# A change to a kernel

A Trainium2 kernel in Tile for eight cores. Each change is traced through the code before it is run; then its result is given, and at the end why.

## The inputs

From the reference program:

~~~python
kernel_name = 'mk_seq_postln_d1_jaxref_r8_e4ae38'
~~~

The reference program's inputs, by name, type and shape, before any split over the cores:

~~~text
L0_attn_hidden_states: bfloat16 [1, 1024, 512]
L0_attn_w_in: bfloat16 [1284, 512]
L0_attn_conv_w: bfloat16 [768, 4]
L0_attn_conv_b: bfloat16 [768]
L0_attn_A_log: bfloat16 [4]
L0_attn_D: bfloat16 [4]
L0_attn_dt_bias: bfloat16 [4]
L0_attn_w_out: bfloat16 [512, 512]
L0_attn_ln1_w: bfloat16 [512]
L0_attn_ln2_w: bfloat16 [512]
L0_attn_gate_w: bfloat16 [1792, 512]
L0_attn_up_w: bfloat16 [1792, 512]
L0_attn_down_w: bfloat16 [512, 1792]
L0_ffn_W_gate: bfloat16 [1376, 512]
L0_ffn_W_up: bfloat16 [1376, 512]
L0_ffn_W_down: bfloat16 [512, 1376]
~~~

## The kernel

This version passes the check below. Lines that stand in the diff are not repeated here, as marked.

~~~python
import numpy as np
from concourse import bass, mybir
AF = mybir.ActivationFunctionType
OP = mybir.AluOpType
BF = mybir.dt.bfloat16
F32 = mybir.dt.float32
ET = mybir.EngineType
EPS = 1e-5
MESH = ("core_a", "core_b", "hbm")
F1, F2 = 1792, 1376
N1, N2 = F1 // 4, F2 // 4
def input_shard_spec():
    rows = (MESH, None)
    quad = (("core_b", "hbm"), "core_a")
    return {
        "L0_attn_gate_w": quad,
        "L0_attn_up_w": quad,
        "L0_attn_down_w": rows,
        "L0_attn_w_out": quad,
        "L0_ffn_W_gate": quad,
        "L0_ffn_W_up": quad,
        "L0_ffn_W_down": rows,
    }
def rank_table():
    tab = np.zeros((8, 128, 64), np.float32)
    for r in range(8):
        t = tab[r, :, :56].reshape(128, 7, 8)
        for j in range(7):
            for k in range(8):
                t[:, j, k] = 1.0 if j < k < r else 0.0
            tab[r, :, 56 + j] = 0.0 if j < r else -30000.0
        tab[r, :, 63] = 1.0 if r else 0.0
    return tab
A1, A2 = 256, 192
B1, B2 = N1 - A1, N2 - A2
def blocks(na, nb):
    out = [(0, i, 128) for i in range(0, 4 * na, 128)]
    return out + [(1, i, min(128, 4 * nb - i)) for i in range(0, 4 * nb, 128)]
BLK1, BLK2 = blocks(A1, B1), blocks(A2, B2)
NA1, NA2 = 4 * A1 // 128, 4 * A2 // 128
GRP1 = [[0, 1, 2, 3], [4, 5, 6, 7], [8, 9, 10, 11], [12, 13]]
GRP2 = [[0, 1, 2], [3, 4, 5], [6, 7, 8], [9, 10]]
def kernel(tc, ins, outs):
    nc = tc.nc
    V, A, G, T = nc.vector, nc.scalar, nc.gpsimd, nc.tensor
    x = ins["L0_attn_hidden_states"][0]
    w_in = ins["L0_attn_w_in"]
    tab_d = nc.inline_tensor(rank_table(), name="rank_tab")
    with tc.sbuf_pool(name="sb", bufs=1) as P, tc.psum_pool(name="ps", bufs=1) as PS, \
            tc.manual_schedule(engines={ET.PE, ET.Activation, ET.DVE, ET.Pool}):
        t = lambda shape, dt, name: P.tile(shape, dt, name=name)
        bank = [PS.tile([128, 512], F32, name=f"bank{i}") for i in range(8)]
        flat = lambda ap: ap.rearrange("p a b -> p (a b)")
        xt = t([128, 512], BF, "xt")
        xh = t([4, 512], BF, "xh")
        wdt = t([4, 512], BF, "wdt")
        wx = t([128, 4, 256], BF, "wx")
        wc = t([128, 4, 512], BF, "wc")
        wz = t([128, 4, 512], BF, "wz")
        cw = t([128, 6, 4], BF, "cw")
        gs_ = t([112, 4, 256], BF, "gs_")
        us_ = t([112, 4, 256], BF, "us_")
        os_ = t([128, 256], BF, "os_")
        ds_ = t([64, F1], BF, "ds_")
        Gs_ = t([86, 4, 256], BF, "Gs_")
        Us_ = t([86, 4, 256], BF, "Us_")
        Ds_ = t([64, F2], BF, "Ds_")
# ... lines 68 to 74 stand in the diff
        col = lambda n: ins[n].rearrange("(k p) -> p k", p=128)
        A.preload_act_table_set("natural_log_exp_and_others")
        apid = nc.scalar.partition_id()
        A.dma_start(out=xt[:], in_=x[bass.ds(apid * 128, 128), :])
        A.dma_start(out=xh[:], in_=x[bass.ds(((apid + 7) % 8) * 128 + 124, 4), :])
        A.dma_start(out=tabt[:], in_=tab_d[bass.ds(apid, 1)].rearrange("o p f -> (o p) f"))
        q = nc.sync
        q.dma_start(out=cw[:], in_=ins["L0_attn_conv_w"].rearrange("(b p) j -> p b j", p=128))
# ... lines 83 to 95 stand in the diff
        halfb = t([128, 128], BF, "halfb")
        Ub = t([128, 128], BF, "Ub")
        Lb = t([128, 128], BF, "Lb")
        Lf = t([128, 128], F32, "Lf")
        idb = t([128, 128], BF, "idb")
        idf = t([128, 128], F32, "idf")
        idh = t([128, 128], BF, "idh")
        eps = t([128, 1], F32, "eps")
        nhalf = t([128, 1], F32, "nhalf")
# ... lines 105 to 124 stand in the diff
        def rows_T(src, n, b):
            q = n // 4
            pt = bank[b][:].bitcast(BF)[:, 0:2 * n].rearrange("p (k f) -> p k f", k=2)
            for j in range(4):
                for k in range(2):
                    T.transpose(pt[:, k, j * q:(j + 1) * q], src[:, j, k * 128:(k + 1) * 128], idb[0:q, 0:q])
            return pt
# ... lines 132 to 138 stand in the diff
        sdB = t([128, 14 - NA1, 64], BF, "sdB")
        sFA = t([128, 4, A2], BF, "sFA")
        sFB = t([128, 4, B2], BF, "sFB")
# ... lines 142 to 148 stand in the diff
        gdB = t([128, 8, 14 - NA1, 64], BF, "gdB")
        gFA = t([128, 4, 8, A2], BF, "gFA")
        gFB = t([128, 4, 8, B2], BF, "gFB")
        gDA = t([128, 8, NA2, 64], BF, "gDA")
        gDB = t([128, 8, 11 - NA2, 64], BF, "gDB")
        SA = t([128, 8, 512], BF, "SA")
        fin = t([128, 512], BF, "fin")
        finA = SA
        junk = t([128, 512], BF, "junk")
        junk2 = t([4, 512], BF, "junk2")
        ss1 = t([128, 2], F32, "ss1")
        r1 = t([128, 2], F32, "r1")
        ln1f = t([128, 4], F32, "ln1f")
        ln2f = t([128, 4], F32, "ln2f")
        cwf = t([128, 6, 4], F32, "cwf")
        diag = t([128, 6, 4, 128], BF, "diag")
        def dg(eng, b, js=range(4)):
            for j in js:
                if eng is V:
                    V.tensor_scalar(out=diag[:, b, j], in0=idh[:], scalar1=cwf[:, b, j:j + 1], scalar2=None, op0=OP.mult)
                elif eng is A:
                    A.mul(out=diag[:, b, j], in_=idh[:], mul=cwf[:, b, j:j + 1])
                else:
                    G.tensor_tensor(out=diag[:, b, j], in0=idh[:], in1=cw[:, b, j:j + 1].to_broadcast([128, 128]), op=OP.mult)
        V.memset(ss1[:], 512.0)
        heat(9)
        V.tensor_copy(out=cwf[:], in_=cw[:])
        dg(V, 2)
        dg(A, 4, (0, 1))
        V.tensor_copy(out=ln1f[:], in_=ln1[:])
        A.activation(out=junk[:], in_=xt[:], func=AF.Square, accum_out=ss1[:, 0:1])
        V.scalar_tensor_tensor(out=junk2[:], in0=xh[:], scalar=1.0, in1=xh[:], op0=OP.mult, op1=OP.mult, accum_out=ss1[0:4, 1:2])
        A.activation(out=r1[:], in_=ss1[:], func=AF.Ln, scale=1.0 / 512, bias=eps[:])
        A.activation(out=r1[:], in_=r1[:], func=AF.Exp, scale=-0.5)
        dg(V, 3, (0, 1))
        xn = t([128, 512], BF, "xn")
        xhn = t([4, 512], BF, "xhn")
        V.tensor_scalar(out=xn[:], in0=xt[:], scalar1=r1[:, 0:1], scalar2=None, op0=OP.mult)
        V.tensor_scalar(out=xhn[:], in0=xh[:], scalar1=r1[0:4, 1:2], scalar2=mask[0:4], op0=OP.mult, op1=OP.mult)
        dg(G, 0)
# ... lines 189 to 194 stand in the diff
        pg = rows_T(gs_, N1, 0)
        heat(2)
        wdtT = t([128, 4, 4], BF, "wdtT")
        A.copy(out=flat(wdtT[:]), in_=wdtp)
        xpa, xpb = (bank[b][:, 0:132].bitcast(BF).rearrange("p (k c) -> p k c", k=2) for b in (2, 6))
        xp = [xpa[:, 0], xpa[:, 1], xpb[:, 0], xpb[:, 1]]
        for k in range(4):
            T.transpose(xp[k][:, 4:132], xn[:, k * 128:(k + 1) * 128], idb[:])
        for k in range(4):
# ... lines 204 to 209 stand in the diff
            A.mul(out=xnT[:, k], in_=xp[k], mul=ln1f[:, k:k + 1])
        dg(V, 3, (2,))
        dtv = t([128, 4], F32, "dtv")
        e1 = t([128, 4], F32, "e1")
        a = t([128, 4], F32, "a")
        eA = t([128, 4], F32, "eA")
        dt = t([128, 4], F32, "dt")
        ahi = t([128, 4], BF, "ahi")
        alo = t([128, 4], BF, "alo")
        u = t([128, 6, 132], BF, "u")
        xbc = t([128, 6, 128], BF, "xbc")
        th = t([128, 6, 128], F32, "th")
        px = bank[4][:, 0:396].rearrange("p (b c) -> p b c", b=3)
        pC = bank[5][:, 0:396].rearrange("p (b c) -> p b c", b=3)
        cx = bank[6][:, 0:256].rearrange("p (b c) -> p b c", b=2)
        cC = bank[7][:].rearrange("p (b c) -> p b c", b=4)
        def proj(dst, w, b, rhs, first):
            for k in range(4):
                T.matmul(dst, lhsT=w[:, k, b * 128:(b + 1) * 128], rhs=rhs[:, k], start=(first and k == 0), stop=(k == 3), skip_group_check=True)
        def conv(dst, b, first):
            T.matmul(dst, lhsT=cb[:, b * 128:(b + 1) * 128], rhs=halfr, start=first, stop=False, skip_group_check=True)
            for j in range(4):
                T.matmul(dst, lhsT=diag[:, b, j], rhs=u[:, b, 1 + j:129 + j], start=False, stop=(j == 3), skip_group_check=True)
        pdt = bank[3][:, 0:4]
        A.activation(out=eA[:], in_=hv[:, 1], func=AF.Exp)
        for k in range(4):
            T.matmul(pdt, lhsT=xnT[:, k, 4:132], rhs=wdtT[:, k], start=(k == 0), stop=(k == 3))
        proj(px[:, 0], wx, 0, xnT, True)
        proj(px[:, 1], wx, 1, xnT, False)
        V.tensor_tensor(out=dtv[:], in0=pdt, in1=hv[:, 0], op=OP.add)
        V.scalar_tensor_tensor(out=e1[:], in0=dtv[:], scalar=-1.0, in1=dtv[:], op0=OP.mult, op1=OP.min)
        A.activation(out=e1[:], in_=e1[:], func=AF.Exp)
        A.activation(out=e1[:], in_=e1[:], func=AF.Ln, bias=1.0)
        A.preload_act_table_set("exp_and_others")
        V.tensor_copy(out=u[:, 0:2], in_=px[:, 0:2])
        V.scalar_tensor_tensor(out=dt[:], in0=dtv[:], scalar=0.0, in1=e1[:], op0=OP.max, op1=OP.add)
        V.scalar_tensor_tensor(out=a[:], in0=dt[:], scalar=-1.0, in1=eA[:], op0=OP.mult, op1=OP.mult)
        for b in range(3):
            proj(pC[:, b], wc, b, xnT, b == 0)
        conv(cx[:, 0], 0, True)
        pde, pae = bank[3][:, 8:12], bank[3][:, 16:20]
        T.matmul(pde, lhsT=Lf[:], rhs=a[:], start=True, stop=True)
        T.matmul(pae, lhsT=onesf[:], rhs=a[:], start=True, stop=True)
        conv(cx[:, 1], 1, False)
        proj(px[:, 2], wc, 3, xnT, True)
        V.tensor_copy(out=ahi[:], in_=a[:])
        V.tensor_tensor(out=alo[:], in0=a[:], in1=ahi[:], op=OP.subtract)
        V.tensor_copy(out=u[:, 2:5], in_=pC)
# ... lines 258 to 297 stand in the diff
        X, Bt = XB[:, 0:128], XB[:, 128:256]
        Xw = t([128, 4, 128], BF, "Xw")
        for h in range(4):
            if h == 3:
                A.mul(out=Xw[:, h], in_=X, mul=dde[:, h:h + 1])
            else:
                V.tensor_scalar(out=Xw[:, h], in0=X, scalar1=dde[:, h:h + 1], scalar2=None, op0=OP.mult)
        A.activation(out=flat(th[:, 2:6]), in_=bank[7][:], func=AF.Tanh)
        pS = [bank[1], bank[4]]
        T.matmul(pS[0][:, 0:256], lhsT=Bt, rhs=flat(Xw[:, 0:2]), start=True, stop=True)
# ... lines 308 to 315 stand in the diff
        T.matmul(pcs[:], lhsT=onesb[:], rhs=flat(UA[:, 1]), start=False, stop=True)
# ... lines 317 to 340 stand in the diff
        for h in range(4):
            V.tensor_tensor(out=gm[:, h], in0=tab3, in1=ae[:, :, h].unsqueeze(1).to_broadcast([128, 7, 8]), op=OP.mult)
        gsum = t([128, 4, 7], F32, "gsum")
# ... lines 344 to 354 stand in the diff
                A.mul(out=CE[:, h, j], in_=CE0[:, h], mul=Gj[:, h, j:j + 1])
# ... lines 356 to 375 stand in the diff
            while m:
                n = min(m, w - f0 % w)
# ... lines 378 to 411 stand in the diff
        V.tensor_tensor(out=hT[:, 0:2], in0=bank[2][:, 0:256].rearrange("p (k f) -> p k f", k=2), in1=ln2[:, 0:2].unsqueeze(2).to_broadcast([128, 2, 128]), op=OP.mult)
        ss2 = t([128, 1], F32, "ss2")
        A.activation(out=junk[:], in_=acc[:], func=AF.Square, accum_out=ss2[:])
        names = []
        def rstd(out, src, scale):
            tmp = t([128, 1], F32, f"rs{len(names)}")
            names.append(0)
            V.tensor_scalar(out=tmp[:], in0=src, scalar1=scale, scalar2=EPS, op0=OP.mult, op1=OP.add)
            G.tensor_tensor(out=out, in0=tmp[:], in1=nhalf[:], op=OP.pow)
        def spread(r, b, name):
            dgr = t([128, 128], F32, name + "d")
            o = t([128, 128], F32, name)
            V.tensor_scalar(out=dgr[:], in0=idf[:], scalar1=r, scalar2=None, op0=OP.mult)
            yield
            T.matmul(bank[b][:, 0:128], lhsT=onesf[:], rhs=dgr[:], start=True, stop=True, skip_group_check=True)
            V.tensor_copy(out=o[:], in_=bank[b][:, 0:128])
            yield o
        def slot(wa, wb, o):
            v = [w[:, o:o + 2].rearrange("p k (a g) f -> p k a (g f)", a=2) for w in (wa, wb)]
            return lambda k, part, f0, m: v[part][:, k % 2, k // 2, f0:f0 + m]
        def glu(raw, nraw, norm, blks, groups, wg, wu, wd, acc, name, first, hooks):
            nb = len(blks)
            pairs = [(0, 1), (3, 4), (6, 7)]
            gts = []
            st = {}
            def down(gi):
                grp, gt = gts[gi]
                for i, f in enumerate(grp):
                    m = blks[f][2]
                    T.matmul(acc, lhsT=gt[0:m, i], rhs=wd(f, m), start=(first and f == 0), stop=(f == nb - 1), skip_group_check=True)
            def mm(gi):
                grp = groups[gi]
                pg, pu = (bank[b] for b in pairs[gi % 3])
                src = raw if gi < nraw else st["norm"]
                for w, pp in ((wg, pg), (wu, pu)):
                    for i, f in enumerate(grp):
                        m = blks[f][2]
                        for k in range(4):
                            T.matmul(pp[0:m, i * 128:(i + 1) * 128], lhsT=w(k, *blks[f]), rhs=src[:, k], start=(i == 0 and k == 0), stop=(k == 3), skip_group_check=True)
            def act(gi):
                grp = groups[gi]
                n = len(grp)
                pg, pu = (bank[b] for b in pairs[gi % 3])
                sg = t([128, 512], BF, f"{name}sg{gi}")
                gt = t([128, 4, 128], BF, f"{name}gt{gi}")
                gf = flat(gt[:])
                m = blks[grp[-1]][2]
                spans = [(0, n, 128)] if m == 128 else [(0, n - 1, 128), (n - 1, n, m)]
                for i0, i1, m in spans:
                    cs = slice(i0 * 128, i1 * 128)
                    if gi < nraw:
                        rB = st["rB"][0:m].unsqueeze(1).to_broadcast([m, i1 - i0, 128])
                        v = lambda ap: ap[0:m, cs].rearrange("p (k f) -> p k f", f=128)
                        gn = t([128, 512], BF, f"{name}gn{gi}")
                        sr = t([128, 512], BF, f"{name}sr{gi}")
                        V.tensor_tensor(out=v(gn), in0=v(pg), in1=rB, op=OP.mult)
                        A.activation(out=sg[0:m, cs], in_=gn[0:m, cs], func=AF.Silu)
                        G.tensor_tensor(out=v(sr), in0=v(sg), in1=rB, op=OP.mult)
                        V.tensor_tensor(out=gf[0:m, cs], in0=pu[0:m, cs], in1=sr[0:m, cs], op=OP.mult)
                    else:
                        A.activation(out=sg[0:m, cs], in_=pg[0:m, cs], func=AF.Silu)
                        V.tensor_tensor(out=gf[0:m, cs], in0=pu[0:m, cs], in1=sg[0:m, cs], op=OP.mult)
# ... lines 474 to 480 stand in the diff
                if gi >= 2:
                    if gi >= 3:
                        down(gi - 3)
                mm(gi)
                if gi in hooks:
                    hooks[gi]()
                if gi >= nraw:
# ... lines 488 to 525 stand in the diff
            r = t([128, 1], F32, name + "r")
            V.bn_stats(out=bs[:], in_=src)
# ... lines 528 to 563 stand in the diff
        with tc.collective(replica_groups=[list(range(8))], shared_outs=[finA[:]], sems=1) as cc:
            cc.remote_dma_broadcast_einops(finA[:], fin[:], remote_sem=cc.sems[0], repeat="R p f -> S p R f")
            cc.wait_inc(cc.sems[0], 16, acquire=[finA[:]])
        nc.sync.dma_start(out=outs[0][0].rearrange("(r p) d -> p r d", p=128), in_=finA[:])
~~~

## The check

Each version is built for the chip and then run in the instruction-level simulator with its race detector on. The run must end, and the outputs must be finite and agree with the reference within bounds. A version can fail by a data race, a semaphore race, a deadlock, NaN or inf, wrong values, a read of memory that it has not written, or a refusal by the build. The simulator fills memory that was never written with NaN and refuses most reads of bytes that still belong to an earlier tile. Tile gives a tile its slot at its first write; tiles of one tag take their slots in the order in which the code first writes them, while other ready work may be reordered; a deadlock over slots is found when the kernel is built.

## Change 1, to the kernel above

~~~diff
--- before.py
+++ after.py
@@ -68,7 +68,7 @@
         Dp_ = t([64, F2], BF, "Dp_")
         ln1 = t([128, 4], BF, "ln1")
         ln2 = t([128, 4], BF, "ln2")
-        cb = t([1, 768], BF, "cb")
+        cb = t([128, 768], BF, "cb")
         hv = t([128, 3, 4], BF, "hv")
         tabt = t([128, 64], F32, "tabt")
         row = lambda n: ins[n].rearrange("(o h) -> o h", o=1)
@@ -83,13 +83,14 @@
         q.dma_start(out=wdt[:], in_=w_in[1280:1284, :])
         q.dma_start_transpose(out=wx[:], in_=w_in[512:768, :])
         q.dma_start(out=gs_[:], in_=ins["L0_attn_gate_w"].rearrange("(j p) d -> p j d", p=112))
-        q.dma_start(out=us_[:], in_=ins["L0_attn_up_w"].rearrange("(j p) d -> p j d", p=112))
         q.dma_start_transpose(out=wc[:], in_=w_in[768:1280, :])
         q.dma_start_transpose(out=wz[:], in_=w_in[0:512, :])
+        q.dma_start(out=us_[:], in_=ins["L0_attn_up_w"].rearrange("(j p) d -> p j d", p=112))
         q.dma_start(out=os_[:], in_=ins["L0_attn_w_out"][:, :])
         q.dma_start(out=ds_[:], in_=ins["L0_attn_down_w"][:, :])
         q.dma_start(out=Gs_[:], in_=ins["L0_ffn_W_gate"].rearrange("(j p) d -> p j d", p=86))
         q.dma_start(out=Us_[:], in_=ins["L0_ffn_W_up"].rearrange("(j p) d -> p j d", p=86))
+        q.dma_start(out=ln2[:], in_=col("L0_attn_ln2_w"))
         q.dma_start(out=Ds_[:], in_=ins["L0_ffn_W_down"][:, :])
         onesb = t([128, 128], BF, "onesb")
         onesf = t([128, 128], F32, "onesf")
@@ -105,20 +106,22 @@
         warm = t([128, 512], BF, "warm")
         V.memset(warm[:], 0.0)
         V.memset(onesf[:], 1.0)
+        V.memset(cb[:], 0.0)
         tri = dict(fill=0.0, base=0)
         G.dma_start(out=ln1[:], in_=col("L0_attn_ln1_w"))
         G.memset(onesb[:], 1.0)
         G.memset(eps[:], EPS)
         G.affine_select(out=idb[:], in_=onesb[:], compare_op=OP.is_equal, pattern=[[-1, 128]], channel_multiplier=1, **tri)
         G.memset(halfb[:], 0.5)
+        G.memset(nhalf[:], -0.5)
         G.affine_select(out=idh[:], in_=halfb[:], compare_op=OP.is_equal, pattern=[[-1, 128]], channel_multiplier=1, **tri)
         G.dma_start(out=hv[:, 0], in_=row("L0_attn_dt_bias").to_broadcast([128, 4]))
         G.dma_start(out=hv[:, 1], in_=row("L0_attn_A_log").to_broadcast([128, 4]))
-        G.dma_start(out=cb[:], in_=row("L0_attn_conv_b"))
+        G.dma_start(out=cb[0:1], in_=row("L0_attn_conv_b"))
         G.affine_select(out=Ub[:], in_=onesb[:], compare_op=OP.is_ge, pattern=[[1, 128]], channel_multiplier=-1, **tri)
         G.affine_select(out=Lf[:], in_=onesf[:], compare_op=OP.is_gt, pattern=[[-1, 128]], channel_multiplier=1, **tri)
         mask = tabt[:, 63:64]
-        halfr = halfb[0:1, :]
+        halfr = halfb[:]
         def heat(n, b=1):
             for _ in range(n):
                 T.matmul(bank[b][:], lhsT=warm[:, 0:128], rhs=warm[:], start=True, stop=True, skip_group_check=True)
@@ -132,7 +135,8 @@
         v4 = lambda ap: ap.rearrange("p (k f) -> p k f", k=4)
         bch = lambda ap: ap.unsqueeze(2).to_broadcast([128, 4, 128])
         rep = lambda ap: ap.unsqueeze(1).to_broadcast([128, 4, 128])
-        s0 = t([128, 264], BF, "s0")
+        s0 = t([128, 8], BF, "s0")
+        sw = t([128, 256], BF, "sw")
         sA = t([128, 4, A1], BF, "sA")
         sB = t([128, 4, B1], BF, "sB")
         sdA = t([128, NA1, 64], BF, "sdA")
@@ -142,7 +146,8 @@
         sDA = t([128, NA2, 64], BF, "sDA")
         sDB = t([128, 11 - NA2, 64], BF, "sDB")
         S = t([128, 512], BF, "S")
-        g0 = t([128, 8, 264], BF, "g0")
+        g0 = t([128, 8, 8], BF, "g0")
+        gw = t([128, 8, 256], BF, "gw")
         gA = t([128, 4, 8, A1], BF, "gA")
         gB = t([128, 4, 8, B1], BF, "gB")
         gdA = t([128, 8, NA1, 64], BF, "gdA")
@@ -189,6 +194,7 @@
         dg(G, 1)
         G.dma_start(out=hv[:, 2], in_=row("L0_attn_D").to_broadcast([128, 4]))
         dg(G, 5)
+        G.memset(sDB[96:128, 10 - NA2], 0.0)
         wdtp = bank[3][:, 256:288].bitcast(BF)[:, 0:16]
         for k in range(4):
             T.transpose(wdtp[:, k * 4:(k + 1) * 4], wdt[:, k * 128:(k + 1) * 128], idb[0:4, 0:4])
@@ -204,6 +210,7 @@
             T.transpose(xp[k][:, 0:4], xhn[:, k * 128:(k + 1) * 128], idb[0:4, 0:4])
         heat(2)
         A.copy(out=sA[:, 0:2], in_=pg[:, :, 0:A1])
+        A.copy(out=sB[:, 0:2], in_=pg[:, :, A1:N1])
         xnT = t([128, 4, 132], BF, "xnT")
         V.tensor_tensor(out=xnT[:, 0:2], in0=xpa, in1=ln1[:, 0:2].unsqueeze(2).to_broadcast([128, 2, 132]), op=OP.mult)
         for k in (2, 3):
@@ -258,40 +265,40 @@
         aend = s0[:, 0:8].bitcast(F32)
         V.tensor_copy(out=aend, in_=pae)
         V.tensor_copy(out=u[:, 5], in_=px[:, 2])
-        po = bank[7][:].bitcast(BF)[:, 0:256]
+        po = bank[0][:].bitcast(BF)[:, 0:256]
         for k in range(2):
             T.transpose(po[:, k * 128:(k + 1) * 128], os_[:, k * 128:(k + 1) * 128], idb[:])
         pu = rows_T(us_, N1, 5)
         dde = t([128, 4], F32, "dde")
         A.activation(out=dde[:], in_=pde, func=AF.Exp)
         A.activation(out=flat(th[:, 0:2]), in_=flat(cx), func=AF.Tanh)
-        A.copy(out=s0[:, 8:264], in_=po)
+        dg(A, 3, (3,))
+        dg(A, 4, (2, 3))
         UA = t([128, 2, 4, 128], BF, "UA")
         V.tensor_tensor(out=dde[:], in0=dde[:], in1=dt[:], op=OP.mult)
-        dg(V, 3, (3,))
-        dg(V, 4, (2, 3))
         V.scalar_tensor_tensor(out=xbc[:, 0:2], in0=th[:, 0:2], scalar=1.0, in1=cx, op0=OP.add, op1=OP.mult)
         xsT, BT, CT = xbc[:, 0], xbc[:, 1], xbc[:, 2:6]
-        G.affine_select(out=Lb[:], in_=onesb[:], compare_op=OP.is_gt, pattern=[[-1, 128]], channel_multiplier=1, **tri)
-        G.affine_select(out=idf[:], in_=onesf[:], compare_op=OP.is_equal, pattern=[[-1, 128]], channel_multiplier=1, **tri)
-        G.memset(nhalf[:], -0.5)
-        G.memset(sDB[96:128, 10 - NA2], 0.0)
-        cm = tc.collective(replica_groups=[list(range(8))], shared_outs=[g0[:], SA[:], gA[:], gB[:], gdA[:], gdB[:]], sems=6)
+        hvD = t([128, 4], F32, "hvD")
+        Did = t([128, 4, 128], BF, "Did")
+        V.tensor_copy(out=hvD[:], in_=hv[:, 2])
+        for h in range(4):
+            V.tensor_scalar(out=Did[:, h], in0=idb[:], scalar1=hvD[:, h:h + 1], scalar2=None, op0=OP.mult)
+        G.tensor_tensor(out=UA[:, 0], in0=rep(Ub[:]), in1=bch(ahi[:]), op=OP.mult)
+        cm = tc.collective(replica_groups=[list(range(8))], shared_outs=[g0[:], gw[:], SA[:], gA[:], gB[:], gdA[:], gdB[:]], sems=7)
         cc = cm.__enter__()
         P2, PR, PK = "R p f -> S p R f", "R p f g -> S p R f g", "R p k f -> S p k R f"
         def send(cc, i, dst, src, pat):
             cc.remote_dma_broadcast_einops(dst[:], src[:], remote_sem=cc.sems[i], repeat=pat)
             cc.wait_inc(cc.sems[i], 16, acquire=[dst[:]])
-        G.tensor_tensor(out=UA[:, 0], in0=rep(Ub[:]), in1=bch(ahi[:]), op=OP.mult)
-        cc.remote_dma_broadcast_einops(g0[:], s0[:], remote_sem=cc.sems[0], repeat=P2)
-        cc.wait_inc(cc.sems[0], 16, acquire=[g0[:]])
+        send(cc, 0, g0, s0, P2)
+        cc.remote_dma_broadcast_einops(gA[:, 0:2], sA[:, 0:2], remote_sem=cc.sems[1], repeat=PK)
         G.tensor_tensor(out=UA[:, 1], in0=rep(Ub[:]), in1=bch(alo[:]), op=OP.mult)
+        G.affine_select(out=Lb[:], in_=onesb[:], compare_op=OP.is_gt, pattern=[[-1, 128]], channel_multiplier=1, **tri)
         pXB = bank[6][:, 256:384].bitcast(BF)
-        for b in (0, 1):
-            conv(cC[:, b], 2 + b, b == 0)
+        conv(cC[:, 0], 2, True)
         T.transpose(pXB[:, 0:128], xsT, idb[:])
         T.transpose(pXB[:, 128:256], BT, idb[:])
-        for b in (2, 3):
+        for b in (1, 2, 3):
             conv(cC[:, b], 2 + b, False)
         XB = t([128, 256], BF, "XB")
         V.tensor_copy(out=XB[:], in_=pXB)
@@ -308,8 +315,7 @@
         T.matmul(pS[1][:, 0:256], lhsT=Bt, rhs=flat(Xw[:, 2:4]), start=True, stop=True)
         V.tensor_copy(out=S[:, 0:256], in_=pS[0][:, 0:256])
         A.copy(out=S[:, 256:512], in_=pS[1][:, 0:256])
-        cc.remote_dma_broadcast_einops(SA[:], S[:], remote_sem=cc.sems[1], repeat=P2)
-        cc.wait_inc(cc.sems[1], 16, acquire=[SA[:]])
+        send(cc, 2, SA, S, P2)
         mdt = t([128, 4, 128], BF, "mdt")
         pcs = bank[2]
         T.matmul(pcs[:], lhsT=onesb[:], rhs=flat(UA[:, 0]), start=True, stop=False)
@@ -317,24 +323,16 @@
         pD = bank[3]
         T.matmul(pD[:], lhsT=Lb[:], rhs=flat(UA[:, 0]), start=True, stop=False)
         T.matmul(pD[:], lhsT=Lb[:], rhs=flat(UA[:, 1]), start=False, stop=True)
-        eD = t([128, 4, 128], BF, "eD")
-        ecs = t([128, 4, 128], BF, "ecs")
-        V.scalar_tensor_tensor(out=CT, in0=th[:, 2:6], scalar=1.0, in1=cC, op0=OP.add, op1=OP.mult)
-        A.copy(out=sA[:, 2:4], in_=pu[:, :, 0:A1])
-        send(cc, 2, gA, sA, PK)
-        A.activation(out=flat(ecs[:]), in_=pcs[:], func=AF.Exp)
-        hvD = t([128, 4], F32, "hvD")
-        Did = t([128, 4, 128], BF, "Did")
-        V.tensor_copy(out=hvD[:], in_=hv[:, 2])
-        for h in range(4):
-            V.tensor_scalar(out=Did[:, h], in0=idb[:], scalar1=hvD[:, h:h + 1], scalar2=None, op0=OP.mult)
         pz = bank[1]
         for b in range(4):
             proj(pz[:, b * 128:(b + 1) * 128], wz, b, xnT[:, :, 4:132], b == 0)
-        pA = bank[6]
-        T.matmul(pA[:], lhsT=BT, rhs=flat(CT), start=True, stop=True)
-        CE0 = t([128, 4, 128], BF, "CE0")
-        V.tensor_tensor(out=CE0[:], in0=CT, in1=ecs[:], op=OP.mult)
+        eD = t([128, 4, 128], BF, "eD")
+        ecs = t([128, 4, 128], BF, "ecs")
+        A.activation(out=flat(ecs[:]), in_=pcs[:], func=AF.Exp)
+        A.copy(out=sw[:], in_=po)
+        A.activation(out=flat(eD[:]), in_=pD[:], func=AF.Exp)
+        G.tensor_tensor(out=mdt[:], in0=rep(Ub[:]), in1=bch(dt[:]), op=OP.mult)
+        send(cc, 3, gw, sw, P2)
         gm = t([128, 4, 7, 8], F32, "gm")
         tab3 = tabt[:, 0:56].rearrange("p (j k) -> p j k", j=7)
         ae = g0[:, :, 0:8].bitcast(F32)
@@ -344,11 +342,13 @@
         V.tensor_reduce(out=gsum[:], in_=gm[:], axis=mybir.AxisListType.X, op=OP.add)
         V.tensor_tensor(out=gsum[:], in0=gsum[:], in1=tabt[:, 56:63].unsqueeze(1).to_broadcast([128, 4, 7]), op=OP.add)
         Gj = t([128, 4, 7], F32, "Gj")
-        A.activation(out=flat(eD[:]), in_=pD[:], func=AF.Exp)
+        V.scalar_tensor_tensor(out=CT, in0=th[:, 2:6], scalar=1.0, in1=cC, op0=OP.add, op1=OP.mult)
+        CE0 = t([128, 4, 128], BF, "CE0")
+        V.tensor_tensor(out=CE0[:], in0=CT, in1=ecs[:], op=OP.mult)
+        pA = bank[6]
+        T.matmul(pA[:], lhsT=BT, rhs=flat(CT), start=True, stop=True)
         A.activation(out=Gj[:], in_=gsum[:], func=AF.Exp)
-        A.preload_act_table_set("silu_and_others")
-        G.dma_start(out=ln2[:], in_=col("L0_attn_ln2_w"))
-        G.tensor_tensor(out=mdt[:], in0=rep(Ub[:]), in1=bch(dt[:]), op=OP.mult)
+        A.copy(out=sA[:, 2:4], in_=pu[:, :, 0:A1])
         CE = t([128, 4, 7, 128], BF, "CE")
         def ce(eng, h, j):
             if eng is A:
@@ -356,20 +356,24 @@
             else:
                 V.tensor_scalar(out=CE[:, h, j], in0=CE0[:, h], scalar1=Gj[:, h, j:j + 1], scalar2=None, op0=OP.mult)
         G.tensor_tensor(out=CE[:, 3], in0=CE0[:, 3].unsqueeze(1).to_broadcast([128, 7, 128]), in1=Gj[:, 3].unsqueeze(2).to_broadcast([128, 7, 128]), op=OP.mult)
+        cc.remote_dma_broadcast_einops(gA[:, 2:4], sA[:, 2:4], remote_sem=cc.sems[1], repeat=PK)
+        cc.wait_inc(cc.sems[1], 32, acquire=[gA[:]])
         for j in range(7):
             ce(V, 0, j)
             ce(V, 1, j)
-            ce(V if j < 3 else A, 2, j)
+            ce(V if j < 2 else A, 2, j)
+        A.preload_act_table_set("silu_and_others")
         ldt = t([128, 4, 128], BF, "ldt")
         V.tensor_tensor(out=ldt[:], in0=eD[:], in1=mdt[:], op=OP.mult)
         att = t([128, 512], BF, "att")
         V.tensor_tensor(out=att[:], in0=pA[:], in1=flat(ldt[:]), op=OP.mult)
         sz = t([128, 512], BF, "sz")
         A.activation(out=sz[:], in_=pz[:], func=AF.Silu)
-        A.copy(out=sB[:, 0:2], in_=pg[:, :, A1:N1])
         A.copy(out=sB[:, 2:4], in_=pu[:, :, A1:N1])
-        send(cc, 3, gB, sB, PK)
-        V.tensor_copy(out=ln2f[:], in_=ln2[:])
+        Dv = Ds_[:].rearrange("p (g f) -> p g f", g=4)
+        G.tensor_copy(out=Dp_[:, 0:4 * A2].rearrange("p (g f) -> p g f", g=4), in_=Dv[:, :, 0:A2])
+        G.tensor_copy(out=Dp_[:, 4 * A2:].rearrange("p (g f) -> p g f", g=4), in_=Dv[:, :, A2:N2])
+        send(cc, 4, gB, sB, PK)
         pd = bank[4][:].bitcast(BF)[:, 0:14 * 64].rearrange("p (f o) -> p f o", o=64)
         for i, (part, f0, m) in enumerate(BLK1):
             base, w = ((0, A1), (A1, B1))[part]
@@ -378,34 +382,42 @@
                 c0 = f0 // w * N1 + base + f0 % w
                 T.transpose(pd[128 - m:128 - m + n, i], ds_[:, c0:c0 + n], idb[0:64, 0:64])
                 f0, m = f0 + n, m - n
+        pG = rows_T(Gs_, N2, 0)
+        pU = rows_T(Us_, N2, 2)
+        heat(3, 3)
         pY = bank[7]
-        T.matmul(pY[:], lhsT=X, rhs=flat(Did[:]), start=True, stop=False, skip_group_check=True)
-        T.matmul(pY[:], lhsT=X, rhs=att[:], start=False, stop=False, skip_group_check=True)
         for j in range(7):
             for h in range(4):
-                T.matmul(pY[:, h * 128:(h + 1) * 128], lhsT=SA[:, j, h * 128:(h + 1) * 128], rhs=CE[:, h, j], start=False, stop=(j == 6), skip_group_check=True)
+                T.matmul(pY[:, h * 128:(h + 1) * 128], lhsT=SA[:, j, h * 128:(h + 1) * 128], rhs=CE[:, h, j], start=(j == 0 and h == 0), stop=False, skip_group_check=True)
+        T.matmul(pY[:], lhsT=X, rhs=flat(Did[:]), start=False, stop=False, skip_group_check=True)
+        T.matmul(pY[:], lhsT=X, rhs=att[:], start=False, stop=True, skip_group_check=True)
+        V.tensor_copy(out=ln2f[:], in_=ln2[:])
+        V.tensor_copy(out=sdA[:], in_=pd[:, 0:NA1])
+        V.tensor_copy(out=sdB[:], in_=pd[:, NA1:14])
+        send(cc, 5, gdA, sdA, PR)
+        send(cc, 6, gdB, sdB, PR)
+        cm.__exit__(None, None, None)
+        V.tensor_copy(out=sFA[:, 0:2], in_=pG[:, :, 0:A2])
+        V.tensor_copy(out=sFB[:, 0:2], in_=pG[:, :, A2:N2])
+        A.copy(out=sFA[:, 2:4], in_=pU[:, :, 0:A2])
+        A.copy(out=sFB[:, 2:4], in_=pU[:, :, A2:N2])
+        pDd = bank[6][:].bitcast(BF)[:, 0:11 * 64].rearrange("p (f o) -> p f o", o=64)
+        for i, (part, f0, m) in enumerate(BLK2):
+            f0 += part * 4 * A2
+            T.transpose(pDd[0:m, i], Dp_[:, f0:f0 + m], idb[0:64, 0:64])
         yT = t([128, 4, 128], BF, "yT")
         V.tensor_tensor(out=flat(yT[:]), in0=pY[:], in1=sz[:], op=OP.mult)
-        V.tensor_copy(out=sdA[:], in_=pd[:, 0:NA1])
-        A.copy(out=sdB[:], in_=pd[:, NA1:14])
-        send(cc, 4, gdA, sdA, PR)
-        send(cc, 5, gdB, sdB, PR)
-        cm.__exit__(None, None, None)
-        Dv = Ds_[:].rearrange("p (g f) -> p g f", g=4)
-        G.tensor_copy(out=Dp_[:, 0:4 * A2].rearrange("p (g f) -> p g f", g=4), in_=Dv[:, :, 0:A2])
-        G.tensor_copy(out=Dp_[:, 4 * A2:].rearrange("p (g f) -> p g f", g=4), in_=Dv[:, :, A2:N2])
-        wo = lambda h, g: g0[:, 4 * (h // 2) + g, 8 + (h % 2) * 128:136 + (h % 2) * 128]
+        wo = lambda h, g: gw[:, 4 * (h // 2) + g, (h % 2) * 128:128 + (h % 2) * 128]
         phT = [bank[2 if k < 2 else 3][:, (k % 2) * 128:(k % 2) * 128 + 128] for k in range(4)]
         acc = bank[5]
         for k in range(4):
             T.matmul(phT[k], lhsT=xt[:, k * 128:(k + 1) * 128], rhs=idb[:], start=(k % 2 == 0), stop=False, skip_group_check=True)
         T.matmul(acc[:], lhsT=idb[:], rhs=xt[:], start=True, stop=False, skip_group_check=True)
-        heat(2, 0)
         for k in (2, 3, 0, 1):
             for h in range(4):
                 T.matmul(phT[k], lhsT=wo(h, k), rhs=yT[:, h], start=False, stop=(h == 3), skip_group_check=True)
         for h in range(4):
-            T.matmul(acc[:], lhsT=yT[:, h], rhs=g0[:, 4 * (h // 2):4 * (h // 2) + 4, 8 + (h % 2) * 128:136 + (h % 2) * 128], start=False, stop=(h == 3), skip_group_check=True)
+            T.matmul(acc[:], lhsT=yT[:, h], rhs=gw[:, 4 * (h // 2):4 * (h // 2) + 4, (h % 2) * 128:128 + (h % 2) * 128], start=False, stop=(h == 3), skip_group_check=True)
         hT = t([128, 4, 128], BF, "hT")
         for k in (2, 3):
             A.mul(out=hT[:, k], in_=phT[k], mul=ln2f[:, k:k + 1])
@@ -474,7 +486,9 @@
                 gts.append((grp, gt))
             ng = len(groups)
             for gi in range(ng):
-                if gi == nraw:
+                if gi == nraw and nraw == 0:
+                    st["norm"] = raw
+                elif gi == nraw:
                     st.update(norm())
                     for g in range(nraw):
                         act(g)
@@ -488,38 +502,31 @@
                     act(gi)
             for gi in range(max(0, ng - 3), ng):
                 down(gi)
+        G.affine_select(out=idf[:], in_=onesf[:], compare_op=OP.is_equal, pattern=[[-1, 128]], channel_multiplier=1, **tri)
         r2 = t([128, 1], F32, "r2")
         rstd(r2[:], ss2[:], 1.0 / 512)
-        sp = spread(r2[:, 0:1], 2, "rB2")
-        next(sp)
+        sp = spread(r2[:, 0:1], 7, "rB2")
+        sB2 = []
         def norm2():
-            rB = next(sp)
+            rB = sB2[0]
             h2T = t([128, 4, 128], BF, "h2T")
             V.tensor_tensor(out=h2T[:], in0=hT[:], in1=rep(rB[:]), op=OP.mult)
             T.matmul(acc[:], lhsT=idb[:], rhs=xt[:], start=False, stop=False, skip_group_check=True)
             return dict(rB=rB, norm=h2T)
-        def shards_GU():
-            pG = rows_T(Gs_, N2, 2)
-            V.tensor_copy(out=sFA[:, 0:2], in_=pG[:, :, 0:A2])
-            V.tensor_copy(out=sFB[:, 0:2], in_=pG[:, :, A2:N2])
-            pU = rows_T(Us_, N2, 2)
-            A.copy(out=sFA[:, 2:4], in_=pU[:, :, 0:A2])
-            A.copy(out=sFB[:, 2:4], in_=pU[:, :, A2:N2])
-        def shards_D():
-            pDd = bank[2][:].bitcast(BF)[:, 0:11 * 64].rearrange("p (f o) -> p f o", o=64)
-            for i, (part, f0, m) in enumerate(BLK2):
-                f0 += part * 4 * A2
-                T.transpose(pDd[0:m, i], Dp_[:, f0:f0 + m], idb[0:64, 0:64])
+        def spread2():
+            next(sp)
+            sB2.append(next(sp))
+        def open2():
             A.copy(out=sDA[:], in_=pDd[:, 0:NA2])
             A.copy(out=sDB[:, 0:10 - NA2], in_=pDd[:, NA2:10])
             A.copy(out=sDB[0:96, 10 - NA2], in_=pDd[0:96, 10])
-            with tc.collective(replica_groups=[list(range(8))], shared_outs=[gFA[:], gDA[:], gFB[:], gDB[:]], sems=4) as c2:
-                send(c2, 0, gFA, sFA, PK)
-                send(c2, 1, gDA, sDA, PR)
-                send(c2, 2, gFB, sFB, PK)
-                send(c2, 3, gDB, sDB, PR)
         glu(hT, 2, norm2, BLK1, GRP1, slot(gA, gB, 0), slot(gA, gB, 2),
-            lambda f, m: (gdA[0:m, :, f, :] if f < NA1 else gdB[0:m, :, f - NA1, :]), acc[:], "m", False, {0: shards_GU, 1: shards_D})
+            lambda f, m: (gdA[0:m, :, f, :] if f < NA1 else gdB[0:m, :, f - NA1, :]), acc[:], "m", False, {0: spread2, 1: open2})
+        with tc.collective(replica_groups=[list(range(8))], shared_outs=[gFA[:], gDA[:], gFB[:], gDB[:]], sems=4) as c2:
+            send(c2, 0, gFA, sFA, PK)
+            send(c2, 1, gDA, sDA, PR)
+            send(c2, 2, gFB, sFB, PK)
+            send(c2, 3, gDB, sDB, PR)
         def stats(src, name):
             bs = t([128, 6], F32, name + "bs")
             mv = t([128, 2], F32, name + "mv")
@@ -528,36 +535,26 @@
             V.bn_aggr(out=mv[:], in_=bs[:])
             return mv, r
         mv, r = stats(acc[:], "lnA")
-        c = t([128, 512], BF, "c")
-        V.tensor_scalar(out=c[:], in0=acc[:], scalar1=mv[:, 0:1], scalar2=None, op0=OP.subtract)
         rstd(r[:], mv[:, 1:2], 1.0)
-        nmr = t([128, 1], F32, "nmr")
-        pcT = bank[2][:, 0:256].bitcast(BF)
-        for k in range(4):
-            T.transpose(pcT[:, k * 128:(k + 1) * 128], c[:, k * 128:(k + 1) * 128], idb[:])
-        cT = t([128, 4, 128], BF, "cT")
-        V.tensor_copy(out=flat(cT[:])[:, 0:256], in_=pcT[:, 0:256])
-        A.copy(out=flat(cT[:])[:, 256:512], in_=pcT[:, 256:512])
-        V.scalar_tensor_tensor(out=nmr[:], in0=mv[:, 0:1], scalar=-1.0, in1=r[:], op0=OP.mult, op1=OP.mult)
-        sp1 = spread(r[:, 0:1], 2, "rB1")
-        next(sp1)
         y1 = t([128, 512], F32, "y1")
         y1h = t([128, 512], BF, "y1h")
         y1l = t([128, 512], BF, "y1l")
-        def norm1():
-            rB = next(sp1)
-            y1T = t([128, 4, 128], BF, "y1T")
-            V.tensor_tensor(out=y1T[:], in0=cT[:], in1=rep(rB[:]), op=OP.mult)
-            A.activation(out=y1[:], in_=acc[:], func=AF.Identity, scale=r[:, 0:1], bias=nmr[:])
-            return dict(rB=rB, norm=y1T)
+        heat(4, 6)
+        V.tensor_scalar(out=y1h[:], in0=acc[:], scalar1=mv[:, 0:1], scalar2=r[:, 0:1], op0=OP.subtract, op1=OP.mult)
+        py = [bank[6][:, 0:128].bitcast(BF), bank[7][:, 0:128].bitcast(BF)]
+        for k in range(4):
+            T.transpose(py[k // 2][:, k % 2 * 128:k % 2 * 128 + 128], y1h[:, k * 128:(k + 1) * 128], idb[:])
+        y1T = t([128, 4, 128], BF, "y1T")
+        V.tensor_copy(out=flat(y1T[:, 0:2]), in_=py[0])
+        A.copy(out=flat(y1T[:, 2:4]), in_=py[1])
+        V.tensor_scalar(out=y1[:], in0=acc[:], scalar1=mv[:, 0:1], scalar2=r[:, 0:1], op0=OP.subtract, op1=OP.mult)
+        G.tensor_tensor(out=y1l[:], in0=y1[:], in1=y1h[:], op=OP.subtract)
+        heat(4, 6)
         def inject():
-            G.tensor_copy(out=y1h[:], in_=y1[:])
-            G.tensor_tensor(out=y1l[:], in0=y1[:], in1=y1h[:], op=OP.subtract)
-        def inject2():
             T.matmul(bank[2][:], lhsT=idb[:], rhs=y1h[:], start=True, stop=False, skip_group_check=True)
             T.matmul(bank[2][:], lhsT=idb[:], rhs=y1l[:], start=False, stop=False, skip_group_check=True)
-        glu(cT, 1, norm1, BLK2, GRP2, slot(gFA, gFB, 0), slot(gFA, gFB, 2),
-            lambda f, m: (gDA[0:m, :, f, :] if f < NA2 else gDB[0:m, :, f - NA2, :]), bank[2][:], "f", False, {1: inject, 2: inject2})
+        glu(y1T, 0, None, BLK2, GRP2, slot(gFA, gFB, 0), slot(gFA, gFB, 2),
+            lambda f, m: (gDA[0:m, :, f, :] if f < NA2 else gDB[0:m, :, f - NA2, :]), bank[2][:], "f", False, {1: inject})
         mv2, rf = stats(bank[2][:], "lnB")
         rstd(rf[:], mv2[:, 1:2], 1.0)
         V.tensor_scalar(out=fin[:], in0=bank[2][:], scalar1=mv2[:, 0:1], scalar2=rf[:, 0:1], op0=OP.subtract, op1=OP.mult)
~~~

### Trace

Step 1. Hunks in order.
- `cb` grows from 1 to 128 partitions. `us_` now loads after the `wc` and `wz` transposes. `ln2` moves to the sync queue.
- `V.memset(cb[:], 0.0)` is added, the DMA goes to `cb[0:1]`, `halfr` becomes `halfb[:]`, and `nhalf` is set earlier.
- `s0`/`g0` are split into 8 columns plus `sw`/`gw` of 256.
- The `sDB` memset and the first half of `sB` move earlier.
- `po` moves from bank 7 to bank 0. Some `dg` work goes from V to A. The collective gets 7 semaphores, and `gA` goes out in two halves on semaphore 1.
- `pz`, CT, `pA`, `eD` and `mdt` are reordered. `pG`, `pU` and `pDd` go to banks 0, 2 and 6. `pY` starts with the SA products.
- `glu` accepts nraw=0. `spread` uses bank 7. `open2` replaces the shard hooks. `c2` follows the first `glu`. The second norm is applied before the second `glu`, with heat in bank 6.

Step 2. Conv bias. `conv` now contracts 128 partitions: `lhsT=cb[:, b*128:...]` with `rhs=halfb[:]`. Rows 1 to 127 come from the memset on V, row 0 from `G.dma_start(out=cb[0:1], ...)`. The two write overlapping bytes, so Tile orders them, memset first as traced. The sum is 0.5·cb[0] plus zeros, the same value as before. No byte is unwritten.

Step 3. Bank 0. `pg` fills 896 bf16 of bank 0, and `po` now overwrites bf16 0 to 255 of it. Does a read of `pg` come later? It was read for `sB[:, 0:2]` after the pz Silu; that line is removed, and `A.copy(out=sB[:, 0:2], in_=pg[:, :, A1:N1])` now stands right after the `sA` copy, before the `po` transposes. Width 448−256=192=B1. Next, `po` must survive until `A.copy(out=sw[:], in_=po)`: the heat calls up to there use bank 1, and `rows_T(Gs_, N2, 0)` is traced after the copy. The `sA` copy before the `po` transposes is what makes the new bank safe.

Step 4. Late bank uses before the first `glu`.
- Bank 2: `pcs` is read into `ecs`, then `pU` (688 bf16) is written, read by two A copies into `sFA`/`sFB`, and only then `phT` opens with start=True.
- Bank 3: `pD` is read into `eD` before `heat(3, 3)`, and `phT` comes after.
- Bank 6: `pA` is read into `att` before the `pDd` transposes.
- Bank 1: `pS[0]` is copied into `S` before `proj(pz...)`.
- Bank 4: both `px` and `pS[1]` are drained before `pd`.
Each pair touches the same PSUM tile, so Tile's tracked dependencies order them across engines.

Step 5. `pY` in bank 7. The first matmul, j=0 h=0, has start=True and clears written-bits of the whole bank while writing columns 0-127. For j=0, h=1..3, bits are clear and the products overwrite; j=1 onward adds; X·Did and X·att then add over all 512 columns, the last with stop=True. The Trainium skill's PSUM page states exactly this overwrite-or-add rule and the bank-wide clearing. There is one start in the bank, so no partial sum is lost. `cC` was consumed by Tanh and CT before. The sum is the same set of terms.

Step 6. Semaphores. Indices used are 0 g0, 1 gA, 2 SA, 3 gw, 4 gB, 5 gdA, 6 gdB: seven, matching `sems=7`. A whole broadcast adds 16 in the other sends. The two gA broadcasts add 32 and the sole wait is `cc.wait_inc(cc.sems[1], 32, acquire=[gA[:]])`. Could the wait pass on one half? One half from all cores gives 16; 32 needs every increment of both halves. No wait at 16 stands between them, so the ambiguity that the DMA page warns about for two DMAs on one semaphore does not arise. Destinations `gA[:, 0:2]` and `gA[:, 2:4]` are disjoint; so are the `sA` halves that A fills at different times.

Step 7. Could an engine order be cyclic, taking waits as blocking Pool? Pool: UA0, send s0 (V wrote `aend` earlier), first gA half, UA1, Lb, send SA, mdt, send gw, CE[:,3], second gA half, Dp_, gB, gdA, gdB.
- SA needs `S`, from `Xw` and `Bt`, needing no later Pool work.
- gw needs `sw`, behind `ecs` on A, needing `pcs`, which needs UA1: earlier on Pool.
- CE[:,3] needs CE0 and Gj; V computes gm from g0, already received, and A runs Gj before the `sA` copy.
- gB needs `sB[:, 2:4]`, behind A's `ce` and `sz`; these need CE0, Gj and `pz`, all earlier.
- gdA needs V's copies after `ce` and `att`; `att` needs `mdt`, earlier.
- A's `dg(A, 3, (3,))` and `dg(A, 4, (2, 3))` follow Tanh of `cx`, whose convs use blocks 0 and 1; the convs that need them come later on PE.
All edges point backwards, and every core runs the same order.

Step 8. First `glu`, banks by trips. gi=0: mm in banks 0,1 (`pG` and `pz` already drained by the sF copies and `sz`), then `spread2`: diag on V from `idf` and `r2`, matmul in bank 7, copy to `rB2`. `yT` read bank 7 earlier. gi=1: banks 3,4, then `open2` copies `pDd` out of bank 6. gi=2: norm2 uses `sB2[0]`, filled at gi=0; act(0), act(1); mm in banks 6,7, both drained. gi=3: down(0), banks 0,1 again after act(0). `idf` is now selected before `spread2` traces its use, and `hT` was read out of its banks. Does `sDB` have its tail? B2=152, 608=4·128+96: rows 0-95 from A, rows 96-127 from the moved memset.

Step 9. `c2` now follows `glu`; its sources `sFA`, `sFB`, `sDA`, `sDB` are all written above it. Nothing in the first `glu` reads gF or gD buffers. The first collective exits before, and four semaphores serve four sends.

Step 10. Second `glu`. nraw=0: at gi=0 `st["norm"] = raw`, then mm takes `src = st["norm"]` = `y1T`; act takes the else branch, so `st["rB"]` is not needed. Loop: mm(0..3), down(0) at gi=3, then 1 to 3. `inject` at gi=1 opens bank 2 with start=True before down(0). `py` halves are 256 bf16 in banks 6 and 7, copied out before the second `heat(4, 6)` and mm(2). `y1l` on Pool has SBUF operands only. y1h+y1l keeps the residual as before; y1T in bf16 equals the rounding previously taken closely enough. `y1` is (acc−mean)·r, the same formula as the Identity with `nmr`.

Step 11. Remaining operands. `ae` of g0 [128,8,8] bitcasts to [128,8,4]; `wo` drops its 8-column offset to match `gw`. `ln2` on sync has single-element runs: 512 descriptors, slow but legal per the DMA page and far below 65,535. V instructions with a PSUM input (CT, att, yT) have only one. Silu is preloaded after the last Exp, and the `ce` calls on A before it are plain multiplies. `cb` already reserved its bytes on all partitions, and the other splits keep their sums, so space is not a concern.

Step 12. No fault was found. The riskiest new access is `po` over `pg` in bank 0, closed by the early `A.copy(out=sA[:, 0:2], ...)`; next comes the shared semaphore 1, closed by the single wait for 32. What stays open is how the unseen collective code treats two broadcasts on one semaphore. The forecast is a pass.

Verdict before the run: it passes the check (chance of passing: 79 in 100).

### Result

The version passed the check.

## Why change 1 passed

A near version read memory that it had not written, or went out of bounds:

~~~text
concourse.bass_interp.WorkerFailure: Worker process crashed during simulation: 2 (exit code 1), 4 (exit code 1), 5 (exit code 1), 6 (exit code 1), 7 (exit code 1), 8 (exit code 1)
Worker 2 raised RuntimeError: Attempt to read data for sbuf tensor xbc_290 (id: 81) accessed memory that's uninitialized
(The other workers' errors are in this exception's `raised`, and on stderr.)
~~~

From that version to this one:

~~~diff
--- before.py
+++ after.py
@@ -327,6 +327,4 @@
         for b in range(4):
             proj(pz[:, b * 128:(b + 1) * 128], wz, b, xnT[:, :, 4:132], b == 0)
-        pA = bank[6]
-        T.matmul(pA[:], lhsT=BT, rhs=flat(CT), start=True, stop=True)
         eD = t([128, 4, 128], BF, "eD")
         ecs = t([128, 4, 128], BF, "ecs")
@@ -348,4 +346,6 @@
         CE0 = t([128, 4, 128], BF, "CE0")
         V.tensor_tensor(out=CE0[:], in0=CT, in1=ecs[:], op=OP.mult)
+        pA = bank[6]
+        T.matmul(pA[:], lhsT=BT, rhs=flat(CT), start=True, stop=True)
         A.activation(out=Gj[:], in_=gsum[:], func=AF.Exp)
         A.copy(out=sA[:, 2:4], in_=pu[:, :, 0:A1])
~~~

The pass turns on the operands of `T.matmul(pA[:], lhsT=BT, rhs=flat(CT), start=True, stop=True)`. `CT` is `xbc[:, 2:6]`. Its only printed writer is `V.scalar_tensor_tensor(out=CT, in0=th[:, 2:6], scalar=1.0, in1=cC, op0=OP.add, op1=OP.mult)`, which the change moves down behind the `gm` and `gsum` work. The version holds because the `pA` matmul moves with it and stands after `CE0`. Tile then records a read after a write, and PE waits for V.

The near version left `pA` right after `proj(pz...)`, above that writer. There Tile has no earlier write of those four blocks to order the read behind, so no semaphore helps. The message names `xbc_290` as read while "uninitialized". Blocks 0 and 1, which include `BT`, are written earlier by `out=xbc[:, 0:2]`, and the moved matmul reads no other part of `xbc` than `BT` and `CT`, so the unwritten part is `CT`.

The deciding rule comes from the code's order and the message: the bytes of a tile that a matmul reads must be written earlier in the code than the matmul. In the kernel before the change, `out=CT` stood above the matmul. A matmul on a chip would take stale bytes there (not run).

The trace in hindsight. The forecast was right. No step decided the real risk, however: step 1 lists CT and `pA` as reordered, yet step 4 follows `pA` only forward into `att`, and no step asks whether `xbc[:, 2:6]` is written above the matmul. Step 12 names `po` over `pg` as riskiest; that is sound (896 bf16 in `pg`, 256 overwritten, early `sA` copy) but is not where the near version broke. Step 7 took the waits as blocking Pool, a stricter supposition than the settled rule: by default `wait_inc` itself holds no engine; later accesses of the acquired buffer wait. The pass settles step 12's open doubt: two broadcasts on semaphore 1 with one wait for 32 are accepted.

To carry over. When a change moves the instruction that writes a tile further down, list every reader of those bytes, the matmul operands behind an alias such as `CT` included, and check that each still stands below the writer.
